# A change to a kernel

A Trainium2 kernel in raw Bass. Each change is traced through the code before it is run; then its result is given, and at the end why.

## The inputs

From the reference program:

~~~python
kernel_name = 'mk_xattn_ffn_d4_seqx_r8_631e70'
~~~

The reference program's inputs, by name, type and shape:

~~~text
x: float32 [64, 64, 128]
ctx_1024: float32 [64, 64, 128]
mask_Bx1xSxS2_ff0: float32 [64, 1, 64, 64]
L0_xattn_wq: float32 [128, 128]
L0_xattn_bq: float32 [128]
L0_xattn_wk: float32 [128, 128]
L0_xattn_bk: float32 [128]
L0_xattn_wv: float32 [128, 128]
L0_xattn_bv: float32 [128]
L0_xattn_wo: float32 [128, 128]
L0_xattn_bo: float32 [128]
L0_xattn_time_decay: float32 []
L0_ffn_router_w: float32 [8, 128]
L0_ffn_w1: float32 [8, 128, 512]
L0_ffn_w2: float32 [8, 512, 128]
L1_ffn_gate_w: float32 [8, 128]
L1_ffn_gate_b: float32 [8]
L1_ffn_W1: float32 [8, 128, 512]
L1_ffn_b1: float32 [8, 512]
L1_ffn_W2: float32 [8, 512, 128]
L1_ffn_b2: float32 [8, 128]
L2_xattn_wq: float32 [128, 16, 8]
L2_xattn_wk: float32 [128, 16, 8]
L2_xattn_wv: float32 [128, 16, 8]
L2_xattn_wo: float32 [16, 8, 128]
L2_ffn_weight: float32 [128, 128]
L2_ffn_bias: float32 [128]
L3_xattn_W_qa: float32 [8, 128, 128]
L3_xattn_b_qa: float32 [8, 128]
L3_xattn_W_ka: float32 [8, 128, 128]
L3_xattn_b_ka: float32 [8, 128]
L3_xattn_W_va: float32 [8, 128, 128]
L3_xattn_b_va: float32 [8, 128]
L3_xattn_W_qt: float32 [8, 128, 128]
L3_xattn_b_qt: float32 [8, 128]
L3_xattn_W_kt: float32 [8, 128, 128]
L3_xattn_b_kt: float32 [8, 128]
L3_xattn_W_vt: float32 [8, 128, 128]
L3_xattn_b_vt: float32 [8, 128]
L3_xattn_W_o: float32 [8, 128, 128]
L3_xattn_b_o: float32 [8, 128]
L3_xattn_W_ffn: float32 [8, 128, 128]
L3_xattn_b_ffn: float32 [8, 128]
L3_xattn_gamma: float32 [8, 128]
L3_xattn_beta: float32 [8, 128]
L3_xattn_gating_factor: float32 [8]
L3_ffn_scale: float32 [128]
L3_ffn_centroids: float32 [8, 128]
L3_ffn_up_w: float32 [8, 128, 512]
L3_ffn_down_w: float32 [8, 256, 128]
~~~

## The kernel

This version passes the check below. Parts that the changes do not touch are left out, as marked.

~~~python
from contextlib import ExitStack
import concourse.bass as bass
from concourse import mybir
ALU = mybir.AluOpType
ACT = mybir.ActivationFunctionType
F32 = mybir.dt.float32
AX_X = mybir.AxisListType.X
NT = 32
NP = 16
SMALL = 2.0 ** -40
NBK = 8
NEG = -1000000000.0
# ... lines 13 to 24 left out
PARTN = 112
RANGE = 3 * PARTN
# ... lines 27 to 41 left out
CST = {"ident": 128, "ones": 128, "tri": 128, "cos": 128, "sin": 128, "dist": 64, "causal": 64, "km8": 4, "km16": 2, "jm": 4, "DS": 128, "DG": 1, "e1": 16, "chunk": 48, "places": 112}
# ... lines 43 to 53 left out
class Eng:
    def __init__(self, e, own):
        self.e, self.own, self.n, self.met, self.prev = e, own, 0, {}, None
    def wait_ge(self, sig, stage, i):
        if i >= 0 and self.met.get(sig.sem.name, 0) < sig.at(stage, i):
            self.met[sig.sem.name] = sig.at(stage, i)
            self.e.wait_ge(sig.sem, sig.at(stage, i))
    def after(self, n):
        if self.met.get(self.own.name, 0) < n:
# ... lines 63 to 68 left out
    def alone(self):
        if self.prev and self.met.get(self.prev[0].name, 0) < self.prev[1]:
# ... lines 71 to 78 left out
def build(nc, x, ctx_in, mask, wsq, rows, consts, wq2, w1a, w2a, w1b, w2b, b1, b2, upw, dnw, out):
    with ExitStack() as es:
# ... lines 81 to 86 left out
        V, S, G, T = nc.vector, nc.scalar, nc.gpsimd, nc.tensor
# ... lines 88 to 96 left out
        K = {"ident": k_ident[:, :]}
# ... lines 98 to 173 left out
        SP["F0"] = (nc.dram_tensor("F0_xbuf", (128 * NS + 8192, RW), F32).ap(), nc.dram_tensor("F0_ybuf", (128 * NS + 128, 128), F32).ap())
        SP["F1"] = (nc.dram_tensor("F1_xbuf", (8192 + 16 * RANGE, RW), F32).ap(), nc.dram_tensor("F1_ybuf", (128 + 16 * RANGE, 128), F32).ap())
        rows_of_tokens = nc.dram_tensor("F1_rows", (128 * NT, 128), F32).ap()
        SP["F3"] = (nc.dram_tensor("F3_xbuf", (128 * NS3, RW3), F32).ap(),)
# ... lines 178 to 183 left out
        b0, b1p, b2p = psum("b0", 512), psum("b1", 512), psum("b2", 512)
        bS = psum("bS", 1024)
        bP = psum("bP", 1024)
        b7 = psum("b7", 512)
        HB = [b2p[:, :], bS[:, 0:512], bS[:, 512:1024], b7[:, :]]
        YB = [bP[:, 0:512], bP[:, 512:1024]]
        ident, ones, tri = K["ident"], K["ones"], K["tri"]
        def centred(t):
            return bP[:, 0:128] if t % 2 and t >= NT - 6 else b7[:, 288:416]
# ... lines 193 to 213 left out
        ld_x = [sig(f"ld_x{q}", 16, A0=1) for q in range(4)]
        ld_mask = sig("ld_mask", 16, A2=1)
# ... lines 216 to 218 left out
        ld_v = [sig(f"ld_v{i}", 16, A1=8) for i in range(4)]
# ... lines 220 to 230 left out
        tl = {L: NT for L in ("A0", "A1", "A2", "A3")}
        pr = {L: NP for L in ("A0", "A1", "A2", "A3")}
        b_vi = sig("b_vi", A0=3)
        b_cb = sig("b_cb", A1=NP, A2=NP)
        b_ve, b_rs = sig("b_ve", **pr), sig("b_rs", **pr)
        b_xn = sig("b_xn", A0=NP, A1=NP, A3=NP)
        b_T, b_Tc, b_On = (sig(n, **pr) for n in ("b_T", "b_Tc", "b_On"))
        b_V, b_nm = sig("b_V", A0=NP, A2=NP, A3=NP), sig("b_nm", A1=NP)
        b_Kx, b_Vc, b_xr = (sig(n, A0=NP, A1=NP, A2=NP) for n in ("b_Kx", "b_Vc", "b_xr"))
        b_QK, b_Qc = sig("b_QK", A0=NP, A2=NP), sig("b_Qc", A0=NP, A2=NP)
        b_OT, b_Oc, b_Y = (sig(n, A0=NP, A2=NP, A3=NP) for n in ("b_OT", "b_Oc", "b_Y"))
        b_xb = sig("b_xb", A0=NP)
        b_SC, b_Se, b_ex = (sig(n, **tl) for n in ("b_SC", "b_Se", "b_ex"))
        b_mx, b_sb = (sig(n, A0=NT, A1=NT, A2=NT) for n in ("b_mx", "b_sb"))
        b_Pa, b_Pb, b_Pc, b_Pd, b_AV = (sig(n, **tl) for n in ("b_Pa", "b_Pb", "b_Pc", "b_Pd", "b_AV"))
        c_vi = sig("c_vi", A3=3)
        c_xb, c_ks, c_qs, c_Vt, c_Vc, c_y, c_ve2, c_rs2, c_N, c_Nc, c_Z, c_xz = (
            sig(n, A3=NP) for n in ("c_xb", "c_ks", "c_qs", "c_Vt", "c_Vc", "c_y", "c_ve2", "c_rs2", "c_N", "c_Nc", "c_Z", "c_xz"))
        c_K, c_rk, c_Q, c_rq, c_Kx = (sig(n, A3=2 * NP) for n in ("c_K", "c_rk", "c_Q", "c_rq", "c_Kx"))
# ... lines 250 to 253 left out
        f_rc = sig("f_rc", F0=2, F1=3, F3=2)
# ... lines 255 to 266 left out
        KINDS = {"A0": 0, "A1": 1, "A2": 2, "A3": 3}
        NEXT = {"A0": "F0", "A1": "F1", "A2": "F2", "A3": "F3"}
        def sp_setup(q):
            q.e.dma_start(ident[:, :], consts["ident"]).then_inc(*ld_id.up)
# ... lines 271 to 283 left out
            q.e.dma_start(SP["F0"][0][8192:128 * NS + 8192, :].rearrange("(p r c) d -> p r (c d)", p=128, c=6),
                          zero[:, 0:6 * RW].unsqueeze(1).to_broadcast([128, NS // 6, 6 * RW])).then_inc(*zeroed.up)
            q.e.dma_start(SP["F0"][1][0:128, :], zero[:, 0:128]).then_inc(*zeroed.up)
            q.e.dma_start(SP["F1"][0][8192 + 8 * RANGE:8192 + 16 * RANGE, :].rearrange("(p r) d -> p r d", p=128),
                          zero[:, 0:128].unsqueeze(1).to_broadcast([128, 21, 128])).then_inc(*zeroed.up)
            q.e.dma_start(SP["F1"][1][0:128, :], zero[:, 0:128]).then_inc(*zeroed.up)
            q.e.dma_start(SP["F3"][0].rearrange("(p r) d -> p r d", p=128),
                          zero[:, 8 * RW + 1 - RW3:8 * RW + 1].unsqueeze(1).to_broadcast([128, NS3, RW3])).then_inc(*zeroed.up)
        def sp_values(q, v):
            q.wait_ge(b_Vc, "A1", v - 4)
# ... lines 294 to 338 left out
        def sp_nearest(q, L):
# ... lines 340 to 343 left out
            q.wait_ge(b_AV, "A3", NT - 1)
# ... lines 345 to 348 left out
        def sp_program(e):
# ... lines 350 to 361 left out
            q.e.dma_start(b2r[:, :, :], b2.unsqueeze(0).to_broadcast([128, 8, 128])).then_inc(*ld_bias.up)
# ... lines 363 to 385 left out
        def ring1(i):
            return uni[0:PARTN, 9728 + 512 * (i % 4):10112 + 512 * (i % 4)].rearrange("p (c d) -> p c d", c=3)
        def rows1(i):
            return uni[0:PARTN, 7168 + 512 * (i % 2):7552 + 512 * (i % 2)].rearrange("p (c d) -> p c d", c=3)
# ... lines 390 to 404 left out
        def product_of(B):
            return b7[:, :] if B % 2 else bP[:, 512:1024]
# ... lines 407 to 411 left out
            return int(c >= SLOTS[0])
        def ranks1_at(h):
            n = 16 * (PARTS1[h][1] - PARTS1[h][0])
            return b1p[:, 0:n], b1p[:, n:2 * n], n
        def place1(t):
            at = 8192 + PARTN * t if t < PARTS1[0][1] else PARTN * (t - PARTS1[0][1])
            return uni[:, at:at + PARTN]
        def places1(h):
            t0, t1 = PARTS1[h]
            at = 8192 if h == 0 else PARTN * (t0 - PARTS1[0][1])
            return uni[:, at:at + PARTN * (t1 - t0)].rearrange("p (t n) -> p t n", n=PARTN)
        def expert1(t):
            return rt[:, 2628 + 24 * t:2652 + 24 * t]
        def part3_of(c):
            return int(c >= SLOTS3[0])
        def ranks3_at(h):
            n = 8 * (PARTS3[h][1] - PARTS3[h][0])
            return b1p[:, 256 * h:256 * h + 2 * n], n
        def ranks_at(h):
            n = 8 * (PARTS[h][1] - PARTS[h][0])
            return (b2p, b7)[h][:, 0:2 * n], n
        def tile(t):
# ... lines 434 to 439 stand in the diff
            p.wait_ge(ld_ctx[g // 2], "su", 0)
            p.wait_ge(s_cc, "su", g - 3)
            for j in range(4):
                ins = T.transpose(context(g)[:, 128 * j:128 * j + 128], cin[:, 4 * g + j, :], ident[:, :])
            ins.then_inc(*s_tr.up)
        def pe_setup(p):
            p.wait_ge(ld_id, "su", 0)
            for g in range(2):
                pe_context(p, g)
            p.wait_ge(ld_wa, "su", 0)
            p.wait_ge(s_bv, "su", 0)
            T.matmul(bS[:, 128:256], su[6], w_("L0o"), start=True, stop=True).then_inc(*s_bo.up)
            p.wait_ge(s_cc, "su", 1)
        def pe_sums(p):
            p.wait_ge(ld_rest, "su", 1)
            p.wait_ge(s_in, "su", 0)
            T.matmul(bS[:, 0:8], ones[:, :], csq[:, :], start=True, stop=True)
            T.matmul(bS[:, 256:384], ones[:, :], w_("L2q"), start=True, stop=True)
            T.matmul(bS[:, 384:512], su[7], w_("ffn3"), start=True, stop=True)
            T.matmul(bS[:, 512:640], ones[:, :], su[8], start=True, stop=True)
            T.transpose(bS[:, 640:768], su[5], ident[:, :]).then_inc(*s_sums.up)
        def pe_ranks(p, L, h):
            o, n = ranks_at(h)
# ... lines 463 to 468 stand in the diff
        def pe_choices(p, L):
            HB3 = [b2p, bS[:, 0:512], bS[:, 512:1024]]
            expert = {}
            def turn(g):
                c, n = GROUPS[g]
                pe_turn(p, L, g, n)
            def up(c):
                g = GROUP_OF[c]
                p.wait_ge(f_ec, L, g)
                p.wait_ge(f_wc, L, c)
                p.wait_ge(f_hA, L, c - 3)
                x_ = xT_of(g)[:, 128 * (c - GROUPS[g][0]):][:, 0:128]
                for j in range(4):
                    ins = T.matmul(HB3[c % 3][:, 128 * j:128 * j + 128], hT_of(c)[1][:, 128 * j:128 * j + 128], x_, start=True, stop=True)
                ins.then_inc(*f_up.up)
            def down(c):
                g = GROUP_OF[c]
                k_ = c - GROUPS[g][0]
                p.wait_ge(f_hA, L, c)
                p.wait_ge(f_yo, L, g - 2)
                for j in range(4):
                    ins = T.matmul(YB[g % 2][:, 128 * k_:128 * k_ + 128], hT_of(c)[0][:, 128 * j:128 * j + 128],
                                   big2[:, bass.ds(expert[c] * 512 + 128 * j, 128)], start=j == 0, stop=j == 3)
                ins.then_inc(*f_dn.up)
            p.wait_ge(b_xr, "A0", NP - 1)
# ... lines 494 to 500 stand in the diff
                    h = part_of(i)
                    p.wait_ge(n_tab, L, h)
                    k = i - SLOTS[0] * h
                    expert[i] = nc.tensor.value_load(etF[h][0:1, k:k + 1], min_val=0, max_val=7)
                    if i == SLOTS[0]:
                        turn(GA)
                    if i == GROUPS[g][0] + 1 and g + 1 < NGF and g + 1 != GA:
                        turn(g + 1)
                    up(i)
                if i >= 2:
                    down(i - 2)
        def pe_pairs(p, L, after):
            kind, F = KINDS[L], NEXT[L]
            after()
            def TR(v):
                src = X[:, 2 * v:2 * v + 2, :] if kind == 2 else pxn[v % 2].rearrange("p (i d) -> p i d", i=2)
                if kind == 2:
                    p.wait_ge(b_cb, L, v)
                else:
                    p.wait_ge(b_xn, L, v)
                p.wait_ge(b_Tc, L, v - 1)
                if kind != 1:
                    p.wait_ge(b_xr, L, v - 4)
                for i in range(2):
                    ins = T.transpose(b0[:, 128 * i:128 * i + 128], src[:, i, :], ident[:, :])
                ins.then_inc(*b_T.up)
            def QK(v):
# ... lines 528 to 531 left out
                T.matmul(b1p[:, 0:256], w_(f"L{kind}k"), CT[:, 256 * v:256 * v + 256], start=True, stop=True)
                p.wait_ge(b_Tc, L, v)
                T.matmul(b1p[:, 256:512], w_(f"L{kind}q"), pxT[v % 2], start=True, stop=True).then_inc(*b_QK.up)
            def VP(v):
                rhs = w_(f"L{kind}v")
                p.wait_ge(b_Vc, L, v - 1)
                if kind == 0 and v == HALF // 2 + 6:
                    p.wait_ge(f_rc, "F0", 0)
                for i in range(2):
                    for b in range(2):
                        keys = CT[:, 256 * v + 128 * i + 64 * b:][:, 0:64]
                        for h in range(2):
                            ins = T.matmul(b2p[64 * h:64 * h + 64, 256 * i + 128 * b:][:, 0:128], keys, rhs, start=True, stop=True)
                ins.then_inc(*b_V.up)
            def SC(t):
                v, i = t // 2, t % 2
                kx = pKx[v % 2][:, 512 * i:512 * i + 512].rearrange("p (h k) -> p h k", h=4)
                if kind == 1:
                    p.wait_ge(b_Se, L, t - 1)
                    for j in range(2):
                        T.matmul(bS[:, 512 * j:512 * j + 512].rearrange("p (h k) -> p h k", h=8), same[:, :],
                                 later[:, :].unsqueeze(1).to_broadcast([128, 8, 64]), start=True, stop=False)
# ... lines 554 to 561 left out
                for e in range(2):
                    for jj in range(2):
                        rows_ = slice(64 * jj, 64 * jj + 64)
                        for b in range(2):
                            tk = slice(64 * b, 64 * b + 64)
                            o = bS[tk, 512 * jj + 256 * e:512 * jj + 256 * e + 256].rearrange("p (h k) -> p h k", h=4)
# ... lines 568 to 570 left out
            def PTr(t):
# ... lines 572 to 576 left out
                for h, gone, made in ((0, b_Pc, b_Pa), (1, b_Pd, b_Pb)):
                    p.wait_ge(gone, L, t - 1)
                    for c in range(4 * h, 4 * h + 4):
                        ins = T.transpose(bP[:, 128 * c:128 * c + 128], pS[t % 3][:, 128 * c:128 * c + 128], ident[:, :])
                    ins.then_inc(*made.up)
            def AV(t):
                w, i = t // 2, t % 2
                p.wait_ge(b_Vc, L, w)
                p.wait_ge(b_Pc, L, t)
                p.wait_ge(b_Pd, L, t)
                p.wait_ge(b_On, L, w - 1)
                for c in range(8):
                    for b in range(2):
                        ins = T.matmul(b7[64 * b:64 * b + 64, 144 * i + 18 * c:144 * i + 18 * c + 18],
                                       pPT[t % 2][:, 128 * c + 64 * b:128 * c + 64 * b + 64],
                                       pV[w % 3][:, 288 * i + 144 * b + 18 * c:288 * i + 144 * b + 18 * c + 18], start=True, stop=True)
                ins.then_inc(*b_AV.up)
            def OTr(w):
                p.wait_ge(b_On, L, w)
                p.wait_ge(b_Tc, L, min(w + 3, NP - 1))
                p.wait_ge(b_xr, L, w - 1)
                for i in range(2):
                    ins = T.transpose(b0[:, 256 + 128 * i:384 + 128 * i], pO[w % 2][:, 128 * i:128 * i + 128], ident[:, :])
                ins.then_inc(*b_OT.up)
            def Y(w):
                p.wait_ge(b_Oc, L, w)
                for i in range(2):
                    ins = T.matmul(b0[:, 128 * i:128 * i + 128], pOT[w % 2][:, 128 * i:128 * i + 128], w_(f"L{kind}o"),
                                   start=True, stop=True)
                ins.then_inc(*b_Y.up)
            def XT(t):
                p.wait_ge(t_xn, F, t // 2)
                if kind == 0 or t // 2 + 2 < NP:
                    p.wait_ge(b_On, L, min(t // 2 + 2, NP - 1))
                p.wait_ge(t_lc, F, t // 2 - 1)
                T.transpose((b7, b2p)[kind][:, 288:416], XA[:, t, 0:128], ident[:, :]).then_inc(*t_xT.up)
            def LG(t):
# ... lines 614 to 629 stand in the diff
                    VP((s + 1) // 2)
                if s % 2 and kind != 1 and pair((s - 5) // 2):
                    Y((s - 5) // 2)
                if kind < 2 and tile(s - 8) and not (kind == 1 and s % 2 == 0 and tile(s - 2)):
                    LG(s - 8)
                if kind == 0 and s == HALF + 10:
                    pe_ranks(p, "F0", 0)
                if kind == 1 and s == PARTS1[0][1] + 10:
                    pe_ranks1(p, "F1", 0)
                if kind == 1 and s == PARTS1[1][1] + 11:
                    pe_ranks1(p, "F1", 1)
                if s % 2 == 0 and kind != 1 and pair(s // 2 + 1):
                    TR(s // 2 + 1)
                if tile(s - 2):
                    AV(s - 2)
                if kind == 1 and s % 2 == 0 and tile(s - 2) and tile(s - 8):
                    LG(s - 8)
                if s % 2 == 0 and pair(s // 2 + 1):
                    QK(s // 2 + 1)
                if s % 2 == 0 and kind != 1 and pair(s // 2 - 2):
                    OTr(s // 2 - 2)
                if kind == 1 and s in TABLED1:
# ... lines 652 to 657 left out
        def pe_cross(p, L):
            def TR(v):
# ... lines 660 to 663 left out
                for i in range(2):
                    ins = T.transpose(b0[:, 128 * i:128 * i + 128], xxn[v % 2][:, 128 * i:128 * i + 128], ident[:, :])
                ins.then_inc(*b_T.up)
            def KR(v, g):
# ... lines 668 to 671 left out
                T.matmul(b1p[:, 0:256], w_(f"k{g}"), keys, start=True, stop=True)
                T.matmul(b1p[:, 256:512], w_(f"k{g}r"), keys, start=True, stop=True).then_inc(*c_K.up)
            def QR(v, g):
# ... lines 675 to 677 left out
                T.matmul(b1p[:, 0:256], w_(f"q{g}"), xxT[v % 2], start=True, stop=True)
                T.matmul(b1p[:, 256:512], w_(f"q{g}r"), xxT[v % 2], start=True, stop=True).then_inc(*c_Q.up)
            def VP(v):
                p.wait_ge(c_Vt, L, v - 1)
                p.wait_ge(c_Nc, L, v - 4)
                for i in range(2):
                    for b in range(2):
                        keys = CT[:, 256 * v + 128 * i + 64 * b:][:, 0:64]
                        for h in range(2):
                            ins = T.matmul(b2p[64 * h:64 * h + 64, 256 * i + 128 * b:][:, 0:128], keys, w_(("va", "vt")[h]),
                                           start=True, stop=True)
                ins.then_inc(*b_V.up)
            def SC(t):
# ... lines 691 to 694 left out
                for g in range(2):
                    kx = xKx[v % 2][:, 1024 * g:1024 * g + 1024].rearrange("p (n i k) -> p n i k", n=4, i=2)
                    for jj in range(2):
                        rows_ = slice(64 * jj, 64 * jj + 64)
                        for b in range(2):
                            tk = slice(64 * b, 64 * b + 64)
                            o = bS[tk, 512 * jj + 256 * g:512 * jj + 256 * g + 256].rearrange("p (n k) -> p n k", n=4)
# ... lines 702 to 704 left out
            def PTr(t):
                p.wait_ge(q_xr, "F2", NBK - 1)
                p.wait_ge(b_ex, L, t)
                for h, gone, made in ((0, b_Pc, b_Pa), (1, b_Pd, b_Pb)):
                    p.wait_ge(gone, L, t - 1)
                    for c in range(4 * h, 4 * h + 4):
                        ins = T.transpose(bP[:, 128 * c:128 * c + 128], xS[t % 3][:, 128 * c:128 * c + 128], ident[:, :])
                    ins.then_inc(*made.up)
            def AV(t):
                w, i = t // 2, t % 2
                p.wait_ge(c_Vc, L, w)
                p.wait_ge(b_Pc, L, t)
                p.wait_ge(b_Pd, L, t)
                p.wait_ge(b_On, L, w - 1)
                for c in range(8):
                    for b in range(2):
                        ins = T.matmul(b7[64 * b:64 * b + 64, 136 * i + 17 * c:136 * i + 17 * c + 17],
# ... lines 722 to 724 left out
            def OTr(w):
# ... lines 726 to 729 left out
                for i in range(2):
                    ins = T.transpose(b0[:, 256 + 128 * i:384 + 128 * i], xO[w % 2][:, 128 * i:128 * i + 128], ident[:, :])
# ... lines 732 to 737 left out
            def N(w):
                p.wait_ge(c_y, L, w)
                p.wait_ge(c_Vt, L, min(w + 3, NP - 1))
                for i in range(2):
                    ins = T.transpose(b2p[:, 128 * i:128 * i + 128], xY[w % 2][:, 128 * i:128 * i + 128], ident[:, :])
                ins.then_inc(*c_N.up)
            def Z(w):
                p.wait_ge(c_Nc, L, w)
                p.wait_ge(b_Oc, L, min(w + 1, NP - 1))
                p.wait_ge(c_y, L, w)
                p.wait_ge(c_xz, L, w - 1)
                for i in range(2):
                    ins = T.matmul(b0[:, 256 + 128 * i:384 + 128 * i], xNT[w % 2][:, 128 * i:128 * i + 128], w_("ffn3"),
                                   start=True, stop=True)
                ins.then_inc(*c_Z.up)
            for s in range(-4, NT + 8):
                if s == HALF3 + 12:
                    pe_ranks3(p, "F3", 0)
                if tile(s - 2):
                    PTr(s - 2)
                if tile(s):
                    SC(s)
                if s % 2:
                    if pair((s + 3) // 2):
                        QR((s + 3) // 2, 0)
                    if pair((s + 1) // 2):
                        VP((s + 1) // 2)
                    if pair((s - 5) // 2):
# ... lines 766 to 771 stand in the diff
                        QR((s + 3) // 2, 1)
                else:
                    if pair(s // 2 + 2):
                        KR(s // 2 + 2, 0)
                        TR(s // 2 + 2)
                    if pair(s // 2 - 3):
# ... lines 778 to 783 stand in the diff
                        pe_centre(p, "F3", s - 9, NP - 1)
                    if s == NT + 4:
                        Z(NP - 1)
                    if pair(s // 2 - 2):
                        OTr(s // 2 - 2)
                if tile(s - 10) and s < NT + 4:
                    pe_products(p, "F3", s - 10)
                if s >= NT + 4 and s % 2 == 0 and tile(s - 10):
                    pe_products(p, "F3", s - 10)
                    pe_products(p, "F3", s - 9)
                if tile(s - 2):
                    AV(s - 2)
                yield
        def pe_centre(p, L, t, seen):
            p.wait_ge(n_xs, L, t // 2)
            p.wait_ge(b_On, "A3", seen)
            p.wait_ge(t_lc, L, t // 2 - 1)
            T.transpose(centred(t), XA[:, t, :], ident[:, :]).then_inc(*t_xT.up)
        def pe_products(p, L, t):
            p.wait_ge(t_xc, L, t)
            T.matmul(b7[:, 416 + 8 * (t % 2):424 + 8 * (t % 2)], xT1[t % 2][:, :], sm("c3"), start=True, stop=True).then_inc(*t_lg.up)
        def pe_ranks3(p, L, h):
            o, n = ranks3_at(h)
            picks = rt[:, 640:640 + n]
            if h == 0:
                p.wait_ge(c_rq, "A3", 2 * NP - 1)
            p.wait_ge(f_oh, L, h)
            T.matmul(o[:, 0:n], ones[:, :], picks, start=True, stop=True)
            T.matmul(o[:, n:2 * n], tri[:, :], picks, start=True, stop=True).then_inc(*f_rk.up)
        def pe_turn(p, L, i, n):
            ring = ring_of(L, i, n)
            p.wait_ge(fetched[i % 4], L, i // 4)
            p.wait_ge(f_ec, L, i - 1)
            for j in range(n):
                ins = T.transpose(b0[:, 128 * j:128 * j + 128], ring[:, j, 0:128], ident[:, :])
            ins.then_inc(*f_et.up)
        def pe_ranks1(p, L, h):
# ... lines 821 to 833 stand in the diff
            def turn(i):
                if i < 8:
                    p.wait_ge(gathered[i], L, 2)
                else:
                    p.wait_ge(fetched[i % 4], L, (i - 8) // 4)
                p.wait_ge(f_ec, L, i - 1)
                for j in range(3):
                    ins = T.transpose(b0[:, PARTN * j:PARTN * j + PARTN], ring1(i)[:, j, :], ident[0:PARTN, 0:PARTN])
                ins.then_inc(*f_et.up)
            def up(i):
                e = i % 8
                xT3 = uni[:, 8192 + 512 * (i % 2):][:, 0:RANGE]
                p.wait_ge(f_ec, L, i)
                p.wait_ge(ld_w[e], L, 1)
                for j in range(4):
                    if j % 2:
                        p.wait_ge(f_hA, L, 2 * (i - 1) + j // 2)
                    else:
                        p.wait_ge(f_hV, L, 2 * (i - 1) + j // 2)
                    T.matmul(HB[j][:, 0:RANGE], W1[:, e, 128 * j:128 * j + 128], xT3, start=True, stop=True).then_inc(*f_up.up)
            def down(i):
                e = i % 8
                h = uni[:, 2048 * (i % 2):2048 * (i % 2) + 2048].rearrange("p (c n) -> p c n", c=4)
                p.wait_ge(f_yo, L, i - 2)
                p.wait_ge(f_hA, L, 2 * i + 1)
                p.wait_ge(f_hV, L, 2 * i + 1)
                for j in range(3):
                    for k in range(4):
                        ins = T.matmul(YB[i % 2][0:PARTN, 128 * j:128 * j + 128], h[:, k, PARTN * j:PARTN * j + PARTN], W2[:, e, k, :],
                                       start=k == 0, stop=k == 3)
                ins.then_inc(*f_dn.up)
            pe_ranks1(p, L, 2)
            pe_table1(p, L, 0, 10, 16)
# ... lines 867 to 872 stand in the diff
            for i in range(16):
                if i + 1 < 16:
                    up(i + 1)
                if i + 2 < 16:
                    turn(i + 2)
                down(i)
        def pe_qlin(p, L, after):
            p.wait_ge(b_Pc, "A2", NT - 1)
            p.wait_ge(b_Pd, "A2", NT - 1)
            p.wait_ge(b_On, "A2", NP - 1)
            for B in range(NBK):
                xq = steps_of(B)[2]
                p.wait_ge(q_out, L, B)
                p.wait_ge(f_xc, L, B - 1)
                for j in range(4):
                    ins = T.transpose(bP[:, 128 * j:128 * j + 128], xq[:, 128 * j:128 * j + 128], ident[:, :])
                ins.then_inc(*f_xT.up)
                p.wait_ge(f_xc, L, B)
                p.wait_ge(q_xr, L, B - 2)
                for j in range(4):
                    o = product_of(B)[:, 128 * j:128 * j + 128]
                    T.matmul(o, turned_of(B)[:, 128 * j:128 * j + 128], wdT[:, :], start=True, stop=False)
                    ins = T.matmul(o, ident[:, :], row("b2ffn"), start=False, stop=True)
# ... lines 896 to 898 left out
        def pe_nearest(p, L):
            xT3 = [turned3(i) for i in range(2)]
            _, hm, hT = zip(*(hidden3(i) for i in range(3)))
            HN = [b2p[:, :], bS[:, 0:512], bS[:, 512:1024]]
            TB = [b1p[:, 0:256], b7[:, 0:256]]
# ... lines 904 to 909 left out
                p.wait_ge(f_hV, L, c - 3)
                T.matmul(HN[c % 3], xT3[g % 2][:, 128 * (c - GROUPS3[g][0]):][:, 0:128],
                         big1[:, bass.ds(expert[c] * 512, 512)], start=True, stop=True).then_inc(*f_up.up)
            def mid(c):
                p.wait_ge(f_hV, L, c)
                p.wait_ge(n_hcV, L, (c - 2) // 2) if c % 2 == 0 else p.wait_ge(n_hcA, L, (c - 2) // 2)
                if c == 1:
                    p.wait_ge(t_lc, L, NP - 1)
                if c == 0:
                    p.wait_ge(f_rc, L, 1)
                for k in range(2):
                    ins = T.transpose(TB[c % 2][:, 128 * k:128 * k + 128], hm[c % 3][:, 128 * k:128 * k + 128], ident[:, :])
                ins.then_inc(*n_ht.up)
            def down(c):
                g = GROUP3_OF[c]
                k_ = c - GROUPS3[g][0]
                p.wait_ge(n_hcV, L, c // 2) if c % 2 == 0 else p.wait_ge(n_hcA, L, c // 2)
                p.wait_ge(f_yo, L, g - 2)
                for k in range(2):
                    ins = T.matmul(YB[g % 2][:, 128 * k_:128 * k_ + 128], hT[c % 3][:, 128 * k:128 * k + 128],
                                   big2[:, bass.ds(expert[c] * 256 + 128 * k, 128)], start=k == 0, stop=k == 1)
                ins.then_inc(*f_dn.up)
# ... lines 932 to 937 stand in the diff
            pe_products(p, L, NT - 2)
            pe_products(p, L, NT - 1)
            for i in range(NS3 + 4):
                if i < NS3:
                    g = GROUP3_OF[i]
                    h = part3_of(i)
                    p.wait_ge(n_tab, L, h)
                    k = i - SLOTS3[0] * h
                    expert[i] = nc.tensor.value_load(etF[h][0:1, k:k + 1], min_val=0, max_val=7)
                    if i == SLOTS3[0]:
                        turn(GA3)
                    if i == GROUPS3[g][0] + 1 and g + 1 < NG3 and g + 1 != GA3:
                        turn(g + 1)
                    up(i)
                if i == 2:
                    pe_ranks3(p, L, 1)
                if 0 <= i - 2 < NS3:
                    mid(i - 2)
                if 0 <= i - 4 < NS3:
                    down(i - 4)
        def pe_program(e):
            p = Eng(e, own["pe"])
            pe_setup(p)
            pe_pairs(p, "A0", lambda: p.wait_ge(ld_small, "su", 0))
            pe_choices(p, "F0")
            pe_pairs(p, "A1", lambda: None)
            pe_sparse(p, "F1")
            pe_pairs(p, "A2", lambda: p.wait_ge(f_yo, "F1", 15))
            after = pe_cross(p, "A3")
# ... lines 967 to 979 left out
        def act_pairs(a, L, after):
# ... lines 981 to 992 left out
            def KX(v):
                if kind == 0:
                    return
                src = CT[:, 256 * v:256 * v + 256] if kind == 1 else b1p[:, 0:256]
# ... lines 997 to 1003 left out
            def QX(v):
# ... lines 1005 to 1008 left out
                for e in range(2):
                    if kind == 0:
                        ins = S.activation(pQx[v % 2][e], b1p[:, 256:512], ACT.Identity, scale=eo[:, e:e + 1], bias=eo[:, 2 + e:3 + e])
                    else:
                        ins = S.activation(pQx[v % 2][e], b1p[:, 256:512], ACT.Copy, scale=eo[:, e:e + 1])
                ins.then_inc(*b_Qc.up)
            def SCc(t):
                a.wait_ge(b_SC, L, t)
                a.wait_ge(b_Pb, L, t - 3)
                S.activation(pS[t % 3], bS[:, :], ACT.Copy).then_inc(*b_Se.up)
            def VC(v):
# ... lines 1020 to 1022 left out
                else:
                    a.wait_ge(b_V, L, v)
                    src = b2p[:, :].rearrange("p (n c h d) -> p n c h d", n=4, c=8, h=2)
                a.wait_ge(b_vi, "A0", 2)
# ... lines 1027 to 1035 left out
            def PTc(t):
                for h, come, gone in ((0, b_Pa, b_Pc), (1, b_Pb, b_Pd)):
                    a.wait_ge(come, L, t)
                    a.wait_ge(b_AV, L, t - 2)
                    S.activation(pPT[t % 2][:, 512 * h:512 * h + 512], bP[:, 512 * h:512 * h + 512], ACT.Copy).then_inc(*gone.up)
# ... lines 1041 to 1044 left out
            def XTc(t):
                a.wait_ge(t_xT, F, t)
                a.wait_ge(t_lg, F, t - 2)
                S.activation(xT1[t % 2][:, :], (b7, b2p)[kind][:, 288:416], ACT.Copy).then_inc(*t_xc.up)
# ... lines 1049 to 1089 left out
        def act_choices(a, L):
            HB3 = [b2p[:, :], bS[:, 0:512], bS[:, 512:1024]]
# ... lines 1092 to 1103 left out
            a.wait_ge(b_xr, "A0", NP - 1)
# ... lines 1105 to 1125 left out
        def act_cross(a, L):
# ... lines 1127 to 1138 left out
            def VT(v):
                a.wait_ge(b_V, L, v)
                a.wait_ge(c_Vc, L, v - 1)
                S.activation(xVt, b2p[:, :], ACT.Copy).then_inc(*c_Vt.up)
# ... lines 1143 to 1145 left out
            def PTc(t):
                for h, come, gone in ((0, b_Pa, b_Pc), (1, b_Pb, b_Pd)):
                    a.wait_ge(come, L, t)
                    a.wait_ge(b_AV, L, t - 2)
                    S.activation(xPT[t % 2][:, 512 * h:512 * h + 512], bP[:, 512 * h:512 * h + 512], ACT.Copy).then_inc(*gone.up)
# ... lines 1151 to 1154 left out
            def NC_(w):
                a.wait_ge(c_N, L, w)
                a.wait_ge(c_Z, L, w - 2)
                S.activation(xNT[w % 2], b2p[:, 0:256], ACT.Copy).then_inc(*c_Nc.up)
# ... lines 1159 to 1247 left out
        def act_qlin(a, L, after):
            def TC(B):
                a.wait_ge(f_xT, L, B)
                a.wait_ge(q_Y, L, B - 2)
                S.activation(turned_of(B), bP[:, 0:512], ACT.Copy).then_inc(*f_xc.up)
# ... lines 1253 to 1272 left out
        def act_nearest(a, L):
            gs, _, hT = zip(*(hidden3(i) for i in range(3)))
            HN = [b2p[:, :], bS[:, 0:512], bS[:, 512:1024]]
# ... lines 1276 to 1280 left out
            for i in range(NS3 + 4):
# ... lines 1282 to 1291 left out
                if 0 <= c < NS3 and c % 2:
                    a.wait_ge(n_ht, L, c)
                    a.wait_ge(f_dn, L, c - 3)
                    S.activation(hT[c % 3], b7[:, 0:256], ACT.Copy).then_inc(*n_hcA.up)
        def act_program(e):
            a = Eng(e, own["act"])
            act_setup(a)
            act_pairs(a, "A0", lambda: None)
            act_choices(a, "F0")
            act_pairs(a, "A1", lambda: None)
            act_sparse(a, "F1")
            act_pairs(a, "A2", lambda: a.wait_ge(f_yo, "F1", 15))
            after = act_cross(a, "A3")
# ... lines 1305 to 1308 left out
        def dve_round(n, src, dst, cols_, amax, bufs):
# ... lines 1310 to 1320 left out
            if n == 3:
                return V.tensor_tensor(blk(a), blk(src), amax[:, 32:32 + nb].unsqueeze(2).to_broadcast(wide_), ALU.mult)
# ... lines 1323 to 1344 left out
            if n == 15:
                return V.tensor_tensor(blk(dst), blk(a), amax[:, 0:nb].unsqueeze(2).to_broadcast(wide_), ALU.mult)
        def dve_setup(d):
# ... lines 1348 to 1355 left out
            V.tensor_copy(su[6], col("bv0c").to_broadcast([128, 128])).then_inc(*s_bv.up)
# ... lines 1357 to 1360 left out
        def dve_inputs(d):
# ... lines 1362 to 1367 left out
            d.tick(V.tensor_tensor(row("bo0"), row("bo0"), bS[:, 128:256], ALU.add))
            d.tick(V.tensor_copy(su[7], col("beta").to_broadcast([128, 128])))
# ... lines 1370 to 1372 left out
        def dve_sums(d):
            d.wait_ge(s_sums, "su", 0)
            d.tick(V.tensor_copy(ny[:, :], bS[:, 0:8]))
            d.tick(V.scalar_tensor_tensor(w_("L2q"), bS[:, 256:384], -1.0 / 128, w_("L2q"), ALU.mult, ALU.add))
            d.tick(V.tensor_tensor(row("bffn3"), row("bffn3"), bS[:, 384:512], ALU.add))
            d.wait_ge(s_in, "su", 0)
            d.tick(V.scalar_tensor_tensor(w_("ffn3"), bS[:, 512:640], -1.0 / 128, su[8], ALU.mult, ALU.add))
            d.after(d.n)
            V.tensor_copy(wdT[:, :], bS[:, 640:768]).then_inc(*s_wc.up)
        def dve_masks(d):
# ... lines 1383 to 1387 left out
            d.tick(V.tensor_copy(same[:, :], ident[:, :]))
# ... lines 1389 to 1420 left out
        def dve_route(d, L, h):
# ... lines 1422 to 1442 left out
            def wide_(a):
                return a.to_broadcast([128, nt, 8])
            def over(a):
                return a.unsqueeze(1).to_broadcast([128, nt, 8])
# ... lines 1447 to 1461 left out
            V.tensor_copy(pre[0][:, 128:128 + 2 * n], ranks_at(h)[0]).then_inc(*f_rc.up)
            d.wait_ge(f_rc, L, h)
# ... lines 1464 to 1482 left out
            yield go(V.tensor_tensor, w4, oh4, by(to).unsqueeze(2).to_broadcast([128, nt, 2, 8]), ALU.mult)
# ... lines 1484 to 1487 left out
            yield go(V.tensor_tensor, ct.rearrange("p (c e) -> p c e", e=8), cum[0][:, 8:16].unsqueeze(1).to_broadcast([128, 48, 8]),
                     K["chunk"][:, :].unsqueeze(2).to_broadcast([128, 48, 8]), ALU.is_le)
# ... lines 1490 to 1509 left out
        def dve_choices(d, L, route, then):
# ... lines 1511 to 1518 left out
            d.wait_ge(b_xr, "A0", NP - 1)
# ... lines 1520 to 1538 left out
        def dve_pairs(d, L, pending=None, route=None, table=None):
# ... lines 1540 to 1570 left out
            def KX(v):
                km = K["km8"][:, :].unsqueeze(2).to_broadcast([128, 4, 128])
                d.wait_ge(b_QK, L, v)
                d.wait_ge(b_SC, L, 2 * v - 3)
                for i in range(2):
                    kx = pKx[v % 2][:, 512 * i:512 * i + 512].rearrange("p (h k) -> p h k", h=4)
                    kin = b1p[:, 128 * i:128 * i + 128].unsqueeze(1).to_broadcast([128, 4, 128])
                    ins = V.scalar_tensor_tensor(kx, kin, col("bk0"), km, ALU.add, ALU.mult)
                ins.then_inc(*b_Kx.up)
            def SC(t):
                s_ = pS[t % 3]
                s3 = s_.rearrange("p (h k) -> p h k", h=16)
                p3 = bS[:, :].rearrange("p (h k) -> p h k", h=16)
# ... lines 1584 to 1593 left out
                if kind == 0:
                    ins = V.scalar_tensor_tensor(s3, p3, 8 ** -0.5, dec[:, :].unsqueeze(1).to_broadcast([128, 16, 64]),
                                                 ALU.mult, ALU.add)
                else:
                    d.wait_ge(ld_mask, L, 0)
                    d.wait_ge(b_rs, L, t // 2)
                    mk = big2[:, 64 * t:64 * t + 64].unsqueeze(1).to_broadcast([128, 16, 64])
# ... lines 1601 to 1605 left out
            def ON(w):
                av = b7[:, 0:288].rearrange("p (n d) -> p n d", d=9)
# ... lines 1608 to 1615 left out
                V.tensor_tensor(pO[w % 2].rearrange("p (n d) -> p n d", d=8), av[:, :, 0:8], den.to_broadcast([128, 32, 8]),
# ... lines 1617 to 1661 left out
            def LC(w):
                lg = lgS[:, 16 * w:16 * w + 16]
                d.wait_ge(t_lg, F, 2 * w + 1)
                if kind == 0:
                    ins = V.tensor_copy(lg, b7[:, 416:432])
                else:
                    ins = V.tensor_tensor(lg.rearrange("p (i e) -> p i e", i=2), b2p[:, 416:432].rearrange("p (i e) -> p i e", i=2),
                                          sm("gb").unsqueeze(1).to_broadcast([128, 2, 8]), ALU.add)
                ins.then_inc(*t_lc.up)
            for s in range(-6, NT + (9 if kind < 2 else 7)):
# ... lines 1672 to 1701 left out
                if kind == 1:
                    for part, (start, stop) in zip(route, PARTS1):
                        if s > stop + 8 and s != PARTS1[1][1] + 11:
                            advance(part, SLOWER1.get(s, 8))
# ... lines 1706 to 1727 left out
        def dve_cross(d, L, route):
# ... lines 1729 to 1740 left out
            def RP(v, g, n, rope, come, gone, sums):
                d.wait_ge(come, L, 2 * v + g)
                d.wait_ge(sums, L, v - 1)
                for i in range(2):
                    tab = K["sin" if i else "cos"][:, :].unsqueeze(1).to_broadcast([128, 2, 128])
                    ins = V.scalar_tensor_tensor(rope[:, 512 * g + 256 * i:512 * g + 256 * i + 256].rearrange("p (i n) -> p i n", i=2),
                                                 b1p[:, 256 * i:256 * i + 256].rearrange("p (i n) -> p i n", i=2),
                                                 col(f"{n}{g}r" if i else f"{n}{g}"), tab, ALU.add, ALU.mult)
                ins.then_inc(*gone.up)
            def SC(t):
                s3 = xS[t % 3].rearrange("p (h k) -> p h k", h=8)
                p3 = bS[:, :].rearrange("p (h k) -> p h k", h=8)
# ... lines 1753 to 1757 left out
                V.tensor_tensor(s3, p3, m_.unsqueeze(2).to_broadcast([128, 8, 128]), ALU.subtract).then_inc(*b_Se.up)
            def ON(w):
                av = b7[:, 0:272].rearrange("p (n d) -> p n d", d=17)
# ... lines 1761 to 1765 left out
                V.tensor_tensor(xO[w % 2].rearrange("p (n d) -> p n d", d=16), av[:, :, 0:16], den.to_broadcast([128, 16, 16]),
# ... lines 1767 to 1805 left out
            def NM(w):
                m = fm[w % 4]
                d.wait_ge(t_rs, "F3", w)
                d.tick(V.scalar_tensor_tensor(m[:, 12:16].rearrange("p (k i) -> p k i", k=2), m[:, 0:3:2].unsqueeze(1).to_broadcast([128, 2, 2]),
# ... lines 1810 to 1846 left out
        def dve_products(d, L, w):
            d.wait_ge(t_lg, L, 2 * w + 1)
            V.tensor_copy(lgS[:, 16 * w:16 * w + 16], b7[:, 416:432]).then_inc(*t_lc.up)
        def dve_route3(d, L, h):
# ... lines 1851 to 1861 left out
            def wide_(a):
                return a.to_broadcast([128, nt, 8])
            def over(a):
                return a.unsqueeze(1).to_broadcast([128, nt, 8])
# ... lines 1866 to 1877 left out
            V.tensor_copy(pre[0][:, 128:128 + 2 * n], ranks3_at(h)[0]).then_inc(*f_rc.up)
            d.wait_ge(f_rc, L, h)
# ... lines 1880 to 1900 left out
            yield go(V.tensor_tensor, ct.rearrange("p (c e) -> p c e", e=8), cum[0][:, 8:16].unsqueeze(1).to_broadcast([128, 48, 8]),
                     K["chunk"][:, :].unsqueeze(2).to_broadcast([128, 48, 8]), ALU.is_le)
# ... lines 1903 to 1907 left out
        def dve_route1(d, L, h):
# ... lines 1909 to 1919 left out
            def wide_(a):
                return a.to_broadcast([128, nt, 8])
            def over(a):
                return a.unsqueeze(1).to_broadcast([128, nt, a.shape[1]])
# ... lines 1924 to 1939 left out
            V.tensor_copy(pre[0][:, 128:128 + 2 * wd], b1p[:, 0:2 * wd]).then_inc(*f_rc.up)
            d.wait_ge(f_rc, L, h)
# ... lines 1942 to 1964 left out
            if last:
                d.wait_ge(f_rk, L, 3)
                V.tensor_copy(tabI[0:PARTN, :], bS[0:PARTN, 0:24]).then_inc(*f_gt.up)
# ... lines 1968 to 1979 left out
        def dve_table1(d, L, h):
# ... lines 1981 to 1988 left out
            yield go(V.tensor_scalar, low, pos, 1.0 / PARTN, 0.5 / PARTN - 0.5 - 8192.0 / PARTN, ALU.mult, ALU.add)
            yield go(V.tensor_scalar, slot, low, MAGIC, MAGIC, ALU.add, ALU.subtract)
            yield go(V.scalar_tensor_tensor, low, slot, -float(PARTN), pos, ALU.mult, ALU.add)
            yield go(V.tensor_tensor, at, slot.to_broadcast([128, nt, 24]), K["chunk"][:, 0:24].unsqueeze(1).to_broadcast([128, nt, 24]), ALU.is_equal)
            yield go(V.tensor_tensor, at, at, ids[:, t0:t1].unsqueeze(2).to_broadcast([128, nt, 24]), ALU.mult)
            d.after(d.n)
            V.tensor_tensor(places1(h), low.to_broadcast([128, nt, PARTN]), K["places"][:, :].unsqueeze(1).to_broadcast([128, nt, PARTN]),
                            ALU.is_equal).then_inc(*f_oh.up)
            yield False
        def dve_sparse(d, L, route, table):
# ... lines 1999 to 2006 left out
            def down(i):
                y = YB[i % 2][0:PARTN, 0:384].rearrange("p (c d) -> p c d", c=3)
# ... lines 2009 to 2011 left out
                V.tensor_tensor(rows1(i), y, b2r[0:PARTN, i % 8, :].unsqueeze(1).to_broadcast([PARTN, 3, 128]), ALU.add).then_inc(*f_yo.up)
# ... lines 2013 to 2027 left out
        def dve_qlin(d, L, after):
            def blk(t):
                return t.rearrange("p (n k) -> p n k", k=32)
            def over(t):
                return t.unsqueeze(2).to_broadcast([128, 16, 32])
# ... lines 2033 to 2109 left out
        def dve_nearest(d, L, route):
            gs, hm, hT = zip(*(hidden3(i) for i in range(3)))
            HN = [b2p[:, :], bS[:, 0:512], bS[:, 512:1024]]
            dve_products(d, L, NP - 1)
            advance(route, 8)
            for i in range(NS3 + 4):
# ... lines 2116 to 2122 left out
                if 0 <= c < NS3 and c % 2 == 0:
                    d.wait_ge(n_ht, L, c)
                    d.wait_ge(f_dn, L, c - 3)
                    V.tensor_copy(hT[c % 3], b1p[:, 0:256]).then_inc(*n_hcV.up)
# ... lines 2127 to 2138 left out
        def dve_program(e):
            d = Eng(e, own["dve"])
            dve_setup(d)
            for step in dve_pairs(d, "A0", None, dve_route(d, "F0", 0)):
# ... lines 2143 to 2145 left out
            second = dve_pairs(d, "A1", "F0", third, table)
# ... lines 2147 to 2154 left out
            after = dve_cross(d, "A3", first)
            blocks = dve_qlin(d, "F2", after)
            for step in dve_pairs(d, "A2", "F1", blocks):
# ... lines 2158 to 2180 left out
        def pool_pairs(g, L, after, pending=None):
# ... lines 2182 to 2214 left out
            def XB(v):
# ... lines 2216 to 2218 left out
                g.raises(G.tensor_tensor(xp, xp, row("bo0").unsqueeze(1).to_broadcast([128, 2, 128]), ALU.add), b_xb, L, v)
            def SB(t):
# ... lines 2221 to 2223 left out
                g.raises(G.tensor_tensor(s3, s3, mx3[t % 3][:, :].unsqueeze(2).to_broadcast([128, 16, 64]), ALU.subtract), b_sb, L, t)
# ... lines 2225 to 2264 left out
        def pool_cross(g, L):
            g.wait_ge(b_AV, "A2", NT - 1)
# ... lines 2267 to 2279 left out
            def LN(v):
# ... lines 2281 to 2292 left out
                g.raises(G.tensor_tensor(xnb[v % 6].rearrange("p (i d) -> p i d", i=2), xxn[v % 2].rearrange("p (i d) -> p i d", i=2),
                                         row("bo3").unsqueeze(1).to_broadcast([128, 2, 128]), ALU.add), c_xb, L, v)
# ... lines 2295 to 2317 left out
            def SL(w):
# ... lines 2319 to 2321 left out
                g.raises(G.tensor_tensor(xs, xs, row("scale3").unsqueeze(1).to_broadcast([128, 2, 128]), ALU.mult), n_xs, "F3", w)
# ... lines 2323 to 2349 left out
        def pool_choices(g, L):
# ... lines 2351 to 2357 left out
            for t in range(HALF):
                pool_gather(g, L, "A1", t)
        def pool_sparse(g, L):
# ... lines 2361 to 2366 left out
            for i in range(8):
                g.wait_ge(f_et, L, i - 2)
                for t in range(*LATE1.get(i, (0, 0))):
                    pool_scatter(g, L, t, 1, 2)
                for j in range(3):
                    G.indirect_dma_start(ring1(i)[:, j, :], None, rows_of_tokens,
                                         bass.IndirectOffsetOnAxis(ap=tabI[0:PARTN, 3 * i + j:3 * i + j + 1], axis=0)).then_inc(*gathered[i].up)
# ... lines 2374 to 2390 left out
        def pool_program(e):
            g = Eng(e, own["pool"])
            pool_pairs(g, "A0", lambda: None)
            pool_choices(g, "F0")
            pool_pairs(g, "A1", lambda: None, "F0")
            pool_sparse(g, "F1")
            pool_pairs(g, "A2", lambda: g.wait_ge(f_yo, "F1", 15), "F1")
            pool_cross(g, "A3")
# ... lines 2399 to 2415 left out
def kernel(**inp):
# ... lines 2417 to 2453 left out
    cst = {
        "ident": np.eye(128, dtype=f), "ones": np.ones((128, 128), f),
# ... lines 2456 to 2462 left out
        "places": wide((8192 + np.arange(PARTN)).astype(f), (128, PARTN)),
# ... lines 2464 to 2467 left out
    arrays = {
        "x": a["x"], "ctx": a["ctx_1024"], "mask": a["mask_Bx1xSxS2_ff0"],
        "wsq": np.stack([sq[n] for n in SQ], 1), "rows": np.stack([rw[n] for n in ROW], 1),
        "c_ident": cst["ident"], "c_wide": np.concatenate([cst[n] for n in WIDES], 1),
# ... lines 2472 to 2481 left out
    build(nc, d["x"], d["ctx"], d["mask"], d["wsq"], d["rows"], {n: d["c_" + n] for n in ("ident", "wide", "small")},
# ... lines 2483 to 2485 left out
~~~

## The check

Each version is built for the chip and then run in the instruction-level simulator with its race detector on. The run must end, and the outputs must be finite and agree with the reference within bounds. A version can fail by a data race, a semaphore race, a deadlock, NaN or inf, wrong values, a read of memory that it has not written, or a refusal by the build. The simulator fills memory that was never written with NaN and refuses most reads of bytes that still belong to an earlier tile.

## Change 1, to the kernel above

~~~diff
--- before.py
+++ after.py
@@ -434,6 +434,10 @@
             return 0 <= t < NT
         def pair(v):
             return 0 <= v < NP
+        WARM = {"A0": {32: 8, 34: 4}, "A1": {0: 6, 1: 3, 2: 4, 34: 6}, "A2": {-2: 48, 2: 6, 3: 3}, "A3": {32: 6, 33: 4, 35: 3, 38: 8}}
+        def pe_busy(bank, n):
+            for i in range(n):
+                T.matmul(bank[:, 0:128], ident[:, :], ident[:, :], start=True, stop=True)
         def context(g):
             return (bP[:, 0:512], bP[:, 512:1024], b7[:, :])[g % 3]
         def pe_context(p, g):
@@ -463,6 +467,9 @@
             both = rt[:, 640:640 + n]
             if h == 0:
                 p.wait_ge(b_Vc, "A0", HALF // 2 + 5)
+                pe_busy(b2p, 6)
+            else:
+                pe_busy(b1p, 12)
             p.wait_ge(f_oh, L, h)
             T.matmul(o[:, 0:n], ones[:, :], both, start=True, stop=True)
             T.matmul(o[:, n:2 * n], tri[:, :], both, start=True, stop=True).then_inc(*f_rk.up)
@@ -494,7 +501,9 @@
             for e in range(8):
                 p.wait_ge(ld_w[e], L, 1)
             pe_ranks(p, L, 1)
+            pe_busy(b1p, 2)
             turn(0)
+            pe_busy(b1p, 2)
             for i in range(NS + 2):
                 if i < NS:
                     g = GROUP_OF[i]
@@ -614,16 +623,26 @@
                 p.wait_ge(t_xc, F, t)
                 T.matmul((b7, b2p)[kind][:, 416 + 8 * (t % 2):424 + 8 * (t % 2)], xT1[t % 2][:, :], sm(f"r{kind}"), start=True, stop=True).then_inc(*t_lg.up)
             for s in range(-2, NT + (9 if kind < 2 else 5)):
+                if kind == 1 and s == 2:
+                    pe_busy(b1p, 3)
+                if kind == 1 and s == NT + 2:
+                    p.wait_ge(b_Pc, L, NT - 1)
+                    p.wait_ge(b_Pd, L, NT - 1)
+                pe_busy((b1p, bP if s > NT else b1p, b7)[kind], WARM[L].get(s, 0))
                 if kind == 1 and tile(s):
                     SC(s)
                 if kind == 1 and s % 2 and tile(s - 8):
                     XT(s - 8)
+                    if s > NT + 1:
+                        pe_busy(bP, 2)
                 if tile(s - 2):
                     PTr(s - 2)
                 if kind != 1 and tile(s):
                     SC(s)
                 if (kind == 0 or kind == 1 and s % 2 == 0) and tile(s - 8):
                     XT(s - 8)
+                    if s > NT + 1:
+                        pe_busy((b1p, bP)[kind], 2)
                 if kind == 1 and s % 2 == 0 and pair(s // 2 + 1):
                     TR(s // 2 + 1)
                 if s % 2 and kind != 1 and pair((s + 1) // 2):
@@ -766,6 +785,8 @@
                         Y((s - 5) // 2)
                     if tile(s - 10) and s < NT + 4:
                         pe_centre(p, "F3", s - 10, min((s - 5) // 2, NP - 1))
+                    if s > NT:
+                        pe_busy(b1p, WARM[L].get(s, 0))
                     if pair((s - 7) // 2) and s < NT + 4:
                         Z((s - 7) // 2)
                     if pair((s + 3) // 2):
@@ -778,6 +799,9 @@
                         N(s // 2 - 3)
                     if pair(s // 2 + 2):
                         KR(s // 2 + 2, 1)
+                    if s == NT:
+                        p.wait_ge(f_rc, "F3", 0)
+                    pe_busy(b1p, WARM[L].get(s, 0))
                     if tile(s - 10):
                         pe_centre(p, "F3", s - 10, min((s - 4) // 2, NP - 1))
                     if s >= NT + 4 and tile(s - 9):
@@ -821,13 +845,16 @@
             counts, before, n = ranks1_at(h)
             picks = rt[:, 256:256 + n]
             p.wait_ge(f_rc, L, h - 1)
+            if h < 2:
+                pe_busy(b1p, 6)
             p.wait_ge(f_oh, L, (0, 2, 3)[h])
             T.matmul(counts, ones[:, :], picks, start=True, stop=True)
             T.matmul(before, tri[:, :], picks, start=True, stop=True).then_inc(*f_rk.up)
         def pe_table1(p, L, h, a, b):
             p.wait_ge(f_oh, L, (1, 4, 5)[h])
             for t in range(a, b):
-                ins = T.matmul(bS[0:PARTN, 0:24], place1(t), expert1(t), start=t == 0, stop=t == NT - 1)
+                ins = T.matmul(bS[0:PARTN, 0:96].rearrange("p (r k) -> p r k", r=4), place1(t), expert1(t).unsqueeze(1).to_broadcast([128, 4, 24]),
+                               start=t == 0, stop=t == NT - 1)
             if b == NT:
                 ins.then_inc(*f_rk.up)
         def pe_sparse(p, L):
@@ -867,6 +894,7 @@
             pe_table1(p, L, 1, *PARTS1[1])
             pe_table1(p, L, 2, *PARTS1[2])
             p.wait_ge(t_lc, L, NP - 1)
+            pe_busy(bP, 22)
             turn(0)
             up(0)
             turn(1)
@@ -932,6 +960,7 @@
             p.wait_ge(c_xz, "A3", NP - 1)
             for e in range(8):
                 p.wait_ge(ld_w[e], L, 1)
+            pe_busy(b1p, 8)
             pe_centre(p, L, NT - 2, NP - 1)
             pe_centre(p, L, NT - 1, NP - 1)
             turn(0)
~~~

### Trace

1. Hunks, in order.
 - `WARM` and `pe_busy(bank, n)`: n matmuls of `ident` by `ident` into `bank[:, 0:128]`, `start=True, stop=True`, no semaphore.
 - `pe_ranks`: 6 into `b2p` (h=0), 12 into `b1p` (h=1).
 - `pe_choices`: 2 and 2 into `b1p` around `turn(0)`.
 - `pe_pairs`: fills from `WARM` into `b1p` (A0), `b1p` or `bP` (A1), `b7` (A2); 3 more into `b1p` at A1 s=2; waits on `b_Pc`, `b_Pd` at s=34 in A1; 2 after a late `XT`.
 - `pe_cross`: fills into `b1p` at s=32, 33, 35, 38, with a wait on `f_rc` F3 index 0 at s=32.
 - `pe_ranks1`: 6 into `b1p` for h<2.
 - `pe_table1`: output widened from `bS[0:PARTN, 0:24]` to 96 columns in four copies.
 - `pe_sparse`: 22 into `bP`. `pe_nearest`: 8 into `b1p`.

2. Operands. `ident` is a 128x128 SBUF tile, fp32, and the output is 128 fp32 columns, 512 bytes of one 2 KiB bank. `pe_setup` waits on `ld_id` before anything else on this queue, so the identity is present. The product is the identity matrix: one on the diagonal, zero elsewhere. Every fill is harmless only if its bank columns hold no live value and no reader is open.

3. `pe_ranks`, h=0, called in A0 at s = HALF+10. Does a fill overwrite V products in `b2p`? The fill stands after `p.wait_ge(b_Vc, "A0", HALF // 2 + 5)`. The last VP before that step, at s = HALF+9, is v = HALF/2+5, the same index, so the evacuation has been counted. The next VP waits on `f_rc`. The real rank products overwrite the same region afterwards. Closed by that wait.

4. A0 fills at s=32 and s=34, and after late `XT`, go to `b1p`. The last `QK` is v=15 at s=28. Its readers are KX on the vector engine and QX on the scalar engine. `SC(30)` and `SC(31)` need both results as operands and were issued at s=30 and 31; the waits that carry this are in lines left out. No `QK` follows. `b1p` in `pe_choices` has no other printed user, since `HB3` is `b2p` and two halves of `bS`, turns use `b0`, and ranks h=1 use `b7`.

5. A1. At s=0, 1, 2 the bank is `b1p`; the key source in A1 is `CT`, and `b_QK` and `b_Qc` have no A1 count, so no reader of `b1p` is open before `pe_ranks1`. At s=34 the bank is `bP`. Is `PTr(31)`, issued at s=33, still being copied? The added waits on `b_Pc` and `b_Pd` at NT-1=31 stand directly before, and `AV(31)` at s=33 already needs them, so neither data loss nor deadlock arises. The `bP` fills after `XT` begin at s=34, behind the same waits.

6. `pe_ranks1`: h=0 has no reader before it; h=1 fills after `p.wait_ge(f_rc, L, h - 1)`, which is raised by the copy out of `b1p`. `pe_table1`: the moving operand is `expert1(t)` repeated four times with step 0, 96 columns, the same bank and the same first matmul with `start`. The reader takes columns 0:24, unchanged. Columns 24:96 lie in the bank already used. The 22 fills into `bP` in `pe_sparse` come after step 5's waits and before `down(0)` first writes there.

7. A2, bank `b7`, entries `{-2: 48, 2: 6, 3: 3}`. At s=-2, are F1's values in `b7` (`HB[3]`) still read? `down(15)` waited on `f_hA` and `f_hV` index 31, so they are consumed. At s=2 the six fills stand at the top of the step, ahead of `AV(0)`, so nothing is live.

8. At s=3, what does `b7[:, 0:128]` hold? The step s=2 ends with `if tile(s - 2): AV(s - 2)`, that is `AV(0)`: w=0, i=0, outputs `b7[64 * b:64 * b + 64, 144 * i + 18 * c:...]`, columns 0 to 143 on all 128 partitions. Step s=3 begins with `pe_busy(b7, 3)` and overwrites columns 0 to 127 with the identity. The Trainium skill's PSUM page says a matmul with `first_mm` overwrites its output, and its TensorE page says matmuls finish in program order. So the identity lands after `AV(0)`.

9. Is `AV(0)` consumed before s=3? `ON(w)` takes `av = b7[:, 0:288]`, both tiles of the pair. `AV(1)`, issued at the end of s=3, writes only columns 144 to 287. Columns 144 to 287 cannot be valid until then, so `ON(0)` must read after the fill. Nothing rewrites columns 0 to 127. The fault does not depend on the schedule.

10. What does `ON(0)` compute? `rearrange("p (n d) -> p n d", d=9)` gives groups of 8 values and a ninth column; `av[:, :, 0:8]` is combined with `den.to_broadcast([128, 32, 8])`, in keeping with the ninth column being the softmax denominator. The first ninth column is 8: in the identity it is 1 on partition 8 and 0 on the other 127. Groups 0 to 13 (columns 0 to 125) are wholly overwritten. A zero denominator gives inf as a reciprocal, and 0 times inf, or 0/0, gives NaN. The lines forming `den` are left out; a guard there would turn this into finite wrong values.

11. A3. At s=32 the wait on `f_rc` F3 index 0 follows `pe_ranks3` h=0 at s = HALF3+12, and protects the rank columns of `b1p`. That the vector engine reaches this increment without later PE work is not visible. The odd-step fills at 33 and 35 come after the last `KR` and `QR`. The 8 fills in `pe_nearest` precede `pe_ranks3` h=1 and `mid`, while h=0 has been read.

12. Weighing: every other fill meets a dead bank or stands behind a wait, with the A3 wait a remote deadlock doubt. The A2 fill at s=3 destroys `AV(0)` on every schedule. The PE order is fixed and the reader is later, so this should not count as a race. The forecast is that zero denominators bring inf or NaN in the third attention block, with finite wrong values the second possibility.

Verdict before the run: it produces NaN or inf (chance of passing: 4 in 100).

### Result

The version produced NaN or inf.

~~~text
NonfiniteError: rd2_0 has 14224 nonfinite elements, 43.408203125%
~~~

## Trying a fix

Step 8. Fourteen damaged denominators on 127 partitions, eight columns each, make exactly 14224, which is 43.408203125% of 128 by 256; `rd2_0` is likely the broadcast `den`. A2 fills need columns outside `b7[:, 0:288]`; `b7[:, 288:416]` keeps every fill.

~~~diff
--- before.py
+++ after.py
@@ -629,5 +629,5 @@
                     p.wait_ge(b_Pc, L, NT - 1)
                     p.wait_ge(b_Pd, L, NT - 1)
-                pe_busy((b1p, bP if s > NT else b1p, b7)[kind], WARM[L].get(s, 0))
+                pe_busy((b1p, bP if s > NT else b1p, b7[:, 288:416])[kind], WARM[L].get(s, 0))
                 if kind == 1 and tile(s):
                     SC(s)
~~~

`AV` and `ON` use only columns 0 to 287, and `XT` and `LG` do not run in A2, so 288 to 415 are dead there. The F1 values of `HB[3]` in 288 to 335 were consumed before A2. At s=3 no `b7` reader is open, since `ON(0)` needs `AV(1)`. The remaining risk is in A3, which the failed run likely never finished: the new wait on `f_rc` F3 index 0 could deadlock. Chance of passing: 87 in 100.

The patched version passed the check.

The run confirms that moving the fills clears the non-finite values, and that the wait on `f_rc` F3 index 0 does not deadlock in the simulator; the patched version was not run on a chip. It cures the overwrite, gives up no fill and adds no wait. "A2 fills need columns outside `b7[:, 0:288]`" is too wide: only the s=3 fills meet live columns, and those are `AV(0)`'s, 0 to 143; nothing is live there at s=-2 and s=2.

## Why change 1 failed

`ON(w)` reads both tiles of a pair, so the columns of `AV(2w)` stay live through the next step. Before the change two things protected them: in A2 no matmul wrote `b7` between `AV(2w)` and `AV(2w+1)`, and `AV` waits on `b_On` of the pair before. A fill has no such wait. A chip would be harmed as well, by the two rules of the skill that step 8 names; with the printed columns they decide the case.

The trace in hindsight. The forecast was right, by the real cause. Steps 8 to 10 decided it.

One detail of step 8 is false: "The step s=2 ends with" `AV(0)`. `QK(2)` follows it in that step; it writes `b1p`, so the finding stands.

Step 10's doubt over a guard in the left-out `den` lines is settled by the message: the values became non-finite. Step 11's doubt over the wait on `f_rc` is settled for the simulator, since the patched version keeps that wait and ends. Steps 4, 5 and 10 rested partly on left-out lines.

To carry over. When filler matmuls are added to a PSUM bank inside a pipelined loop, list the columns that earlier steps leave there for a reader that is not yet known to have finished, and compare them with the filler's columns at each step number where it runs; other columns serve only where no other engine can be accessing that bank and quadrant meanwhile, as `ON(0)` cannot before `AV(1)`.
